# A change to a kernel

A Trainium2 kernel in Tile. Each change is traced through the code before it is run; then its result is given, and at the end why.

## The inputs

From the reference program:

~~~python
kernel_name = 'mk_adj_preln_d4_adj_256_f066d0'
~~~

The reference program's inputs, by name, type and shape:

~~~text
x: float32 [128, 64, 256]
adj: float32 [64, 64]
L0_gnn_Wg0: float32 [256, 256]
L0_gnn_bg0: float32 [256]
L0_gnn_Wg1: float32 [256, 256]
L0_gnn_bg1: float32 [256]
L0_gnn_Wih: float32 [4, 1024, 256]
L0_gnn_Whh: float32 [4, 1024, 256]
L0_gnn_bih: float32 [4, 1024]
L0_gnn_bhh: float32 [4, 1024]
L1_gnn_W1: float32 [512, 256]
L1_gnn_b1: float32 [512]
L1_gnn_g1: float32 [512]
L1_gnn_be1: float32 [512]
L1_gnn_W2: float32 [256, 512]
L1_gnn_b2: float32 [256]
L1_gnn_g2: float32 [256]
L1_gnn_be2: float32 [256]
L2_gnn_W: float32 [3, 256, 256]
L2_gnn_bias: float32 [256]
L3_gnn_Wqkv: float32 [256, 768]
L3_gnn_Wo: float32 [256, 256]
~~~

## The kernel

This version passes the check below. Parts that the changes do not touch are left out, as marked.

~~~python
from contextlib import ExitStack
import concourse.bass as bass
import concourse.tile as tile
from concourse import mybir
from concourse.bass import ts
from concourse.masks import make_identity
from concourse._compat import with_exitstack
F32 = mybir.dt.float32
AF = mybir.ActivationFunctionType
ALU = mybir.AluOpType
AX = mybir.AxisListType
P = 128
# ... lines 13 to 15 left out
def kernel_body(ctx: ExitStack, tc: tile.TileContext, a: dict, out: bass.AP):
# ... lines 17 to 21 left out
    SUP = 512
# ... lines 23 to 38 left out
    const = ctx.enter_context(tc.tile_pool(name="const", bufs=1))
# ... lines 40 to 52 left out
    def new_banks(**n):
        for scope, _ in reversed(list(banks.values())):
            scope.close()
        banks.clear()
        for name, bufs in n.items():
            scope = ExitStack()
            banks[name] = scope, scope.enter_context(tc.tile_pool(
                name=name, bufs=bufs, space=bass.MemoryType.PSUM, reuse_waits="tile"))
    def bank(pool="psum"):
        return banks[pool][1].tile([P, 512], F32, tag="ps", name="ps")
    new_banks(psum=8)
# ... lines 64 to 119 left out
    def row_sums():
        nc.vector.reduce_sum(rs_col, adj_bd, axis=AX.X)
        nc.vector.tensor_scalar_mul(rsb, con["bg0"], rs_col)
        ps = bank()
# ... lines 124 to 155 left out
    def normalize(dd):
        ps = bank()
        nc.tensor.matmul(ps[:, :P], ones, dd, start=True, stop=True)
        nc.vector.scalar_tensor_tensor(ahT, ahT, deg[:, 3:4], ps[:, :P], op0=ALU.mult, op1=ALU.mult)
    def bcast_q(t):
        return t[:, None, :].to_broadcast([P, Q, t.shape[1]])
    def norm_of(pool, src):
# ... lines 163 to 170 left out
        nc.vector.scalar_tensor_tensor(rn[:, 1, :], mv[:, :, 0], -1.0, rn[:, 0, :],
                                       op0=ALU.mult, op1=ALU.mult)
        return rn
    def normalize_relu(h, src, rn):
        for q in range(Q):
            nc.scalar.activation(h[:, q, :], src[:, q, :], AF.Relu,
                                 bias=rn[:, 1, q : q + 1], scale=rn[:, 0, q : q + 1])
# ... lines 178 to 182 left out
    def aggregate(pool, h, mT, tag, bufs=None):
        g = pool.tile([P, KC, SUP], F32, tag=tag, name=tag, bufs=bufs)
        for c in range(KC):
            p_ = bank()
# ... lines 187 to 190 left out
    def to_token_major(src, add, dst):
        for q2 in range(0, Q, 2):
            p_ = bank().rearrange("p (q d) -> p q d", q=2)
# ... lines 194 to 196 left out
            nc.vector.tensor_add(dst[:, q2 : q2 + 2, :], add[:, q2 : q2 + 2, :], p_)
# ... lines 198 to 254 left out
    ROUND, HALF = 10.0, SUP // 2
    with tc.tile_pool(name="pa", bufs=2) as pa, tc.tile_pool(name="pax", bufs=3) as pax:
        events, wih0, made = [], [], []
        def graph_part(s):
            t0, v = ROUND * s, {}
            def at(t, fn, *args):
                events.append((t0 + t, len(events), fn, args))
# ... lines 262 to 278 left out
            def shift(qs):
                nc.vector.scalar_tensor_tensor(v["rn"][:, 1, qs], v["mv"][:, qs, 0], -1.0,
                                               v["rn"][:, 0, qs], op0=ALU.mult, op1=ALU.mult)
            def relu(q):
                nc.scalar.activation(v["h"][:, q, :], v["xt"][:, q, :], AF.Relu,
                                     bias=v["rn"][:, 1, q : q + 1], scale=v["rn"][:, 0, q : q + 1])
            def aggregate0(g, h, c):
                if c == 0:
                    v[g] = pa.tile([P, KC, SUP], F32, tag=g, name=g)
                p_ = v["p", g, c] = bank()
# ... lines 289 to 293 left out
            def weigh(k):
                p_ = v["W", k] = bank().rearrange("p (q d) -> p q d", q=2)
# ... lines 296 to 307 left out
            def g_(c, n):
                return v["g1"][:, c, ts(n, HALF)]
            def sums(k):
                if k == 0:
                    v["t"] = pa.tile([P, 4, HALF], F32, tag="t", name="t")
# ... lines 313 to 315 left out
            def product(name, j):
                new = ("q", name) not in v
                if new:
                    v["q", name] = bank()[:, :HALF]
# ... lines 320 to 322 left out
            def begun(o, n, name):
                if name == "c":
                    v["h2"] = pa.tile([P, KC, SUP], F32, tag="h2", name="h2")
                nc.vector.scalar_tensor_tensor(
                    v["h2"][:, o, ts(n, HALF)].rearrange("p (q n) -> p q n", q=2),
                    rs_row[:, None, :].to_broadcast([P, 2, P]), con["bg1"][:, o : o + 1],
                    v["q", name].rearrange("p (q n) -> p q n", q=2), op0=ALU.mult, op1=ALU.add)
            def add(o, n, name):
                h2 = v["h2"][:, o, ts(n, HALF)]
                nc.vector.tensor_add(h2, h2, v["q", name])
            def direct(o):
                p_ = bank()
# ... lines 335 to 339 left out
                nc.vector.scalar_tensor_tensor(
                    v["h2"][:, o, :].rearrange("p (q n) -> p q n", q=Q), bcast_q(rs_row),
                    con["bg1"][:, o : o + 1], p_.rearrange("p (q n) -> p q n", q=Q),
                    op0=ALU.mult, op1=ALU.add)
# ... lines 344 to 392 left out
            at(late + 0.9, add, 0, 0, "a")
            at(late + 2.3, begun, 1, 1, "b")
            at(late + 2.7, begun, 0, 1, "a")
            at(late + 4.0, add, 0, 1, "b")
            at(late + 4.4, add, 1, 1, "a")
# ... lines 398 to 422 left out
        for _, _, fn, args in sorted(events, key=lambda e: e[:2]):
            fn(*args)
# ... lines 425 to 434 left out
    class First:
        def __init__(self, s, pool="psum"):
# ... lines 437 to 440 left out
        def turn(self, k):
# ... lines 442 to 444 left out
            v["T", k] = bank(self.pool).rearrange("p (q d) -> p q d", q=2)
# ... lines 446 to 473 left out
        def relu(self, q):
            v = self.v
            nc.scalar.activation(v["h"][:, q, :], v["xt"][:, q, :], AF.Relu,
                                 bias=v["rn"][:, 1, q : q + 1], scale=v["rn"][:, 0, q : q + 1])
        def agg(self, c):
# ... lines 479 to 481 left out
            v["p", c] = bank(self.pool)
# ... lines 483 to 492 left out
    def at(t, fn, *args):
        events.append((t, len(events), fn, args))
# ... lines 495 to 522 left out
    def gate(t0, st, j, l, w, gi, fn):
# ... lines 524 to 526 left out
        def product(bank_, k):
            if bank_ not in r:
                r[bank_] = bank()
            first_ = (bank_, k) in (("a", 1), ("b", 5), ("c", 2))
# ... lines 531 to 533 left out
            nc.tensor.matmul(wide(p_[:, :N]), wih[0][:, OF[k], gi, :], x_,
                             start=first_, stop=(j == 0), skip_group_check=True)
# ... lines 536 to 545 left out
        def act(n, hc, bank_=None):
            m = gi * KC + hc
            to = r["G"][:, :, hc, :N] if n is None else slot(n, hc)
            nc.scalar.activation(to, r[bank_][:, :N] if bank_ else to, fn,
                                 bias=lbias[:, l, m : m + 1])
        def add(n, hc, bank_):
# ... lines 552 to 559 left out
        at(t0 + 3.1, add, 0, 0, "c")
        at(t0 + 4, copy, nc.vector.tensor_copy, 1, 1, "b")
        at(t0 + 6, copy, nc.scalar.copy, 1, 0, "a")
        at(t0 + 10, add, 1, 1, "a")
        at(t0 + 11, act, 1, 1)
        at(t0 + 12, add, 1, 0, "b")
# ... lines 566 to 568 left out
    def both(fn, st, *tiles):
        def one(n):
            fn(*((t["G"] if isinstance(t, dict) and "G" in t else st["c"])[:, n, :, : st["N"]]
# ... lines 572 to 575 left out
    def step(t0, st, j, last, l, w, short_next):
# ... lines 577 to 582 left out
        for name, gi, fn in GATES:
            if j or name != "f":
                g[name], end[name] = gate(t, st, j, l, w, gi, fn)
# ... lines 586 to 664 left out
    def begin(s, t_load, t_turn=None, t_stats=None, t_relu=None, t_agg=None):
# ... lines 666 to 683 left out
        for when, fn in ((t_load, f.load), (t_turn, turned), (t_stats, stats), (t_relu, relus), (t_agg, aggs)):
            if when:
                at(t + when, fn)
# ... lines 687 to 695 left out
    for _, _, fn, args in sorted(events, key=lambda e: e[:2]):
        fn(*args)
    lstm.close()
    def bn_coeffs(name, co, stats, c):
# ... lines 700 to 702 left out
        scale, shift, v = (co[:, k, c : c + 1] for k in range(3))
        nc.gpsimd.tensor_add(v, mv[:, 1:2], eps)
        nc.gpsimd.tensor_tensor(v, v, mhalf[:, :1], ALU.pow)
        nc.gpsimd.tensor_mul(scale, v, prm[:, 1, c : c + 1])
        nc.gpsimd.tensor_mul(shift, mv[:, 0:1], scale)
        nc.gpsimd.tensor_sub(shift, prm[:, 2, c : c + 1], shift)
    co1 = const.tile([P, 3, HC], F32, tag="co1", name="co1")
    co2 = const.tile([P, 3, KC], F32, tag="co2", name="co2")
    spare = ctx.enter_context(tc.tile_pool(name="spare", bufs=1, reuse_waits="tile"))
    hbuf = [spare.tile([P, KC, GRP], F32, tag="hS", name="hS"), *hT]
    with tc.tile_pool(name="pz", bufs=1, reuse_waits="tile") as pz:
# ... lines 714 to 721 left out
        new_banks(gates=5, rest=3)
# ... lines 723 to 725 left out
        def at(t, fn, *args):
            events.append((t, len(events), fn, args))
        def half(i, g):
            t0, r = GATE * (2 * i + g), {}
            z = {(n, o): zslot(2 * i + n, 2 * g + o) for n in range(2) for o in range(2)}
            def product(name, j):
                new = name not in r
                if new:
                    r[name] = bank("gates")
# ... lines 735 to 740 left out
            def evict(n, o, name):
                m = 2 * g + o
                nc.scalar.activation(z[n, o], r[name], AF.Identity, bias=con["bn1"][:, 0, m : m + 1])
            def add(n, o, name):
# ... lines 745 to 756 left out
            for t, fn, n, o, name in (((2.6, evict, 0, 0, "a"), (3.3, add, 0, 0, "c"),
                                       (3.45, evict, 1, 1, "b"), (4.35, evict, 1, 0, "a"),
                                       (5.2, add, 1, 0, "b"), (6.02, add, 1, 1, "a"),
                                       (late_a + 0.9, evict, 0, 1, "a")) if end else
                                      ((2.75, evict, 0, 0, "a"), (3.5, add, 0, 0, "c"),
                                       (4.5, evict, 1, 1, "b"), (5.35, evict, 1, 0, "a"),
                                       (7.1, add, 1, 0, "b"), (7.95, add, 1, 1, "a"),
                                       (GATE + 1.9, evict, 0, 1, "a"))):
                at(t0 + t, fn, n, o, name)
# ... lines 766 to 800 left out
        def second_product(i):
# ... lines 802 to 806 left out
            def relu(n, c, shared=False):
                if shared:
                    nc.vector.tensor_scalar(z(n, c), z(n, c), co1[:, 0, c : c + 1],
                                            co1[:, 1, c : c + 1], op0=ALU.mult, op1=ALU.add)
                    nc.vector.tensor_scalar_max(z(n, c), z(n, c), 0.0)
                else:
                    nc.scalar.activation(z(n, c), z(n, c), AF.Relu, bias=co1[:, 1, c : c + 1],
                                         scale=co1[:, 0, c : c + 1])
# ... lines 815 to 833 left out
            def product(name, j, ks=(0, 1)):
                new = name not in banks
                if new:
                    banks[name] = bank("gates" if i % 2 else "rest")
# ... lines 838 to 843 left out
            def evict(to, o, name):
                nc.scalar.activation(to, banks[name], AF.Identity, bias=con["bn2"][:, 0, o : o + 1])
            def add(to, src, name):
# ... lines 847 to 851 left out
            def at(t, fn, *args):
                events.append((t0 + slot * t, len(events), fn, args))
            def at_us(t, fn, *args):
                events.append((B + t, len(events), fn, args))
            if i < 2:
# ... lines 857 to 877 left out
                at_us((20.1, 25.6)[i], evict, y(0, 0), 0, "a")
                at_us((20.85, 26.2)[i], add, y(0, 0), y(0, 0), "c")
                at_us((22.6, 26.9)[i], stats, 0, 0)
                at_us((22.1, 26.8)[i], evict, y(1, 1), 1, "b")
                at_us((22.8, 30.1)[i], lambda: evict(sum_of("T2", 0), 0, "a"))
                at(7 if i == 0 else 5, product, "a", 6)
            else:
                for k, (n, c) in enumerate(((0, 1), (0, 3), (0, 0), (0, 2), (1, 0), (1, 2), (1, 1), (1, 3))):
                    at(-4 + 0.5 * k if i == 2 else (-6.3, -5.8, -5.3, -4.4, -3.9, -3.4, -2.4, -1.9)[k],
                       relu, n, c)
                for k, engine in enumerate((nc.vector, nc.gpsimd)):
                    for name, t in (("T1", -0.7 if i == 2 else -2.8), ("T3", 0.1), ("T2", 0.6), ("T4", 1.6)):
                        at(t, sums, name, k, engine)
                for t, name, j in ((0, "c", 2), (1, "a", 1), (3, "b", 5), (5, "a", 6)):
                    at(t, product, name, j)
                at(2.2, evict, y(0, 0), 0, "a")
                at(3.1, add, y(0, 0), y(0, 0), "c")
                at(3.6, stats, 0, 0)
                at(4, evict, y(1, 1), 1, "b")
                at(6, lambda: evict(sum_of("T2", 0), 0, "a"))
            for t, name, j in ((9, "a", 7), (11, "b", 3), (13, "a", 4)):
                at(t, product, name, j)
            at(10, lambda: add(y(1, 1), y(1, 1), "a"))
            at(10.5, stats, 1, 1)
            at(12, lambda: add(y(1, 0), sum_of("T2", 0), "b"))
            at(12.5, stats, 1, 0)
            at(14.2, lambda: evict(y(0, 1), 1, "a"))
            at(15, stats, 0, 1)
            if i == NS // 2 - 1:
                for c in range(KC):
                    at((12.7, 15.1)[c], bn_coeffs, "bn2", co2, st2, c)
        def emit(until):
            now = [e for e in events if e[0] < until]
            events[:] = [e for e in events if e[0] >= until]
            for _, _, fn, args in sorted(now, key=lambda e: e[:2]):
                fn(*args)
        for i in range(NS // 2):
            second_product(i)
        emit(B + 18.0)
        front.close()
        last.close()
        late = ctx.enter_context(tc.tile_pool(name="late", bufs=1, side="right", reuse_waits="tile"))
        adj4 = load_const("adj4", parts_d, [P, 4, P], late)
        adj3, smask = adj4[:, 0:3, :], adj4[:, 3, :]
        wl2 = late.tile([P, 7, 3, P], F32, tag="wl2", name="wl2")
        for o in range(2):
            for c in range(2):
                nc.sync.dma_start(wl2[:, 2 * o + c], a["W"].rearrange(
                    "m (c p) (o n) -> o c p m n", c=2, o=2)[o, c])
        bl2 = row_bcast("bl2", a["bias"], D, late)
        wqk = late.tile([P, KC, D], F32, tag="wqk", name="wqk")
        aqk = late.tile([P, 7, P], F32, tag="aqk", name="aqk")
        wvo = late.tile([P, KC, D], F32, tag="wvo", name="wvo")
        wqkv = weight("wqkv", a["Wqkv"], late)
        wo = weight("wo", a["Wo"], late)
        for k in range(4):
            if k != 2:
                at(B + 60 + 5.16 * k, weight_sum, wl2, k)
        with tc.tile_pool(name="tp", bufs=2, reuse_waits="tile") as tp_:
            tp.append(tp_)
            emit(1e9)
        new_banks(psum=8)
        wT = late.tile([P, 3 * KC, D], F32, tag="wT", name="wT")
        for k in range(3):
            p_ = bank().rearrange("p (d c) -> p d c", d=KC)
            for d in range(KC):
                for c in range(KC):
                    nc.tensor.transpose(p_[:, d, ts(c, P)], wqkv[:, c, ts(k * KC + d, P)], ident)
            nc.scalar.copy(wT[:, k * KC : (k + 1) * KC, :], p_)
        def weight_product(left, right, to):
            p_ = bank().rearrange("p (c m) -> p c m", c=KC)
            for c in range(KC):
                for d in range(KC):
                    nc.tensor.matmul(p_[:, c, :], wT[:, left * KC + d, ts(c, P)], right[:, d, :],
                                     start=(d == 0), stop=(d == KC - 1))
            nc.scalar.copy(to, p_)
        weight_product(0, wT[:, KC : 2 * KC, :], wqk)
        def qk_weights(k):
            if k < 4:
                o, c = divmod(k, 2)
# ... lines 958 to 964 stand in the diff
            tc.tile_pool(name="pc1", bufs=1, reuse_waits="tile") as pc1:
        events = []
        def rest(s, at, only_pair, t_T, t_n, t_G, t_W, t_sums, t_Y, t_relu3, t_h, t_QH, t_S, t_soft, t_E, t_O, end):
            first_, v = s == 0, {}
            y = [yslot(s, c) for c in range(KC)]
            def two(p_):
                return p_.rearrange("p (q d) -> p q d", q=2)
            def q2s(k):
                return slice(2 * k, 2 * k + 2)
            def load():
# ... lines 975 to 986 stand in the diff
                    v["T2"] = [two(bank()) for _ in range(2)]
                for q in range(Q):
                    nc.tensor.transpose(v["T2"][q // 2][:, q % 2, ts(c, P)], y[c][:, ts(q, P)], ident)
            def turn(k):
                if k == 0:
                    v["x2"] = pc.tile([P, Q, D], F32, tag="x2", name="x2", bufs=3)
                v["T"] = two(bank())
                for q in range(2):
                    for c in range(KC):
                        nc.tensor.transpose(v["T"][:, q, ts(c, P)], y[c][:, ts(2 * k + q, P)], ident)
            def turned(k):
                nc.vector.tensor_add(v["x2"][:, q2s(k)], v["x1"][:, q2s(k)], v["T2"][k] if first_ else v["T"])
            def norm(src, tag, halves, t_rows, t_relu):
                def new():
                    v["st"] = pc.tile([P, Q, 6], F32, tag="ln_st", name="ln_st", bufs=4)
                    v["mv"] = pc.tile([P, Q, 2], F32, tag="ln_mv", name="ln_mv", bufs=4)
                    v["rn"] = pc.tile([P, 2, Q], F32, tag="ln_rn", name="ln_rn", bufs=4)
                    v[tag] = pc.tile([P, Q, D], F32, tag=tag, name=tag)
                def stats(q):
                    nc.vector.bn_stats(v["st"][:, q, :], v[src][:, q, :])
                    nc.vector.bn_aggr(v["mv"][:, q, :], v["st"][:, q, :])
                def root(qs):
                    rn, nm = v["rn"][:, 0, qs], v["rn"][:, 1, qs]
                    nc.vector.tensor_scalar_add(rn, v["mv"][:, qs, 1], EPS)
                    nc.vector.tensor_scalar_mul(nm, v["mv"][:, qs, 0], -1.0)
                    nc.gpsimd.tensor_tensor(rn, rn, mhalf[:, : qs.stop - qs.start], ALU.pow)
                    nc.gpsimd.tensor_mul(nm, nm, rn)
                def relu(q):
                    nc.scalar.activation(v[tag][:, q, :], v[src][:, q, :], AF.Relu,
                                         bias=v["rn"][:, 1, q : q + 1], scale=v["rn"][:, 0, q : q + 1])
                at(min(t_rows) - 0.01, new)
                for q in range(Q):
                    at(t_rows[q // 2] + 0.6 * (q % 2), stats, q)
                for k, qs in enumerate((q2s(0), q2s(1)) if halves else (slice(0, Q),)):
                    at(t_relu[k] - 1.5, root, qs)
                    for q in range(qs.start, qs.stop):
                        at(t_relu[k] + 0.6 * (q - qs.start), relu, q)
            def biased(q):
                nc.gpsimd.tensor_add(v["x2"][:, q, :], v["x2"][:, q, :], bl2)
            def graphs3(c, k):
                if "ag" not in v:
                    v["ag"] = pc.tile([P, KC, 3, SUP], F32, tag="ag3", name="ag3")
                half = [bank()[:, : 6 * T].rearrange("p (q k n) -> p q k n", q=2, k=3)
                        for _ in range(2)]
                for q in range(2):
                    for b in range(2):
                        r = slice(b * T, (b + 1) * T)
                        nc.tensor.matmul(half[b][:, q], v["h2"][r, 2 * k + q, ts(c, P)], adj3[r, :, r],
                                         start=True, stop=True)
                for b in range(2):
                    copy = nc.vector.tensor_copy if b else nc.scalar.copy
                    to = v["ag"][:, c, :, 2 * k * P : (2 * k + 2) * P]
                    copy(to.rearrange("p k (q n) -> p q k n", q=2)[:, :, :, b * T : (b + 1) * T], half[b])
            def g_(c, n):
                return v["ag"][:, c, :, ts(n, HALF)]
            def gsum(k):
                if k == 0:
                    v["t2"] = late.tile([P, 3 * KC, D], F32, tag="wT", name="tg")
                t1, t2 = v["t2"][:, 0:3], v["t2"][:, 3:6]
                if k == 0:
                    nc.gpsimd.tensor_sub(t1, g_(0, 1), g_(0, 0))
                elif k == 1:
                    nc.gpsimd.tensor_sub(g_(0, 1), g_(1, 1), g_(0, 1))
                elif k == 2:
                    nc.gpsimd.tensor_add(t2, g_(0, 1), g_(0, 0))
                else:
                    nc.gpsimd.tensor_sub(g_(1, 0), g_(1, 0), t2)
# ... lines 1054 to 1060 stand in the diff
                    for m in range(3):
                        nc.tensor.matmul(v["g", name][:, p_, :], x_[:, m, ts(p_, P)], wl2[:, OF[j], m, :],
                                         start=new and p_ == m == 0,
                                         stop=m == 2 and (name, j) in (("a", 4), ("b", 3), ("c", 2)),
                                         skip_group_check=True)
            def gdirect(k, q):
                if q == 0:
                    v["W"] = two(bank())
                for o in range(KC):
                    for c in range(KC):
                        for m in range(3):
                            nc.tensor.matmul(v["W"][:, q, ts(o, P)], v["ag"][:, c, m, ts(2 * k + q, P)],
                                             wl2[:, 2 * o + c, m, :], start=(c == 0 and m == 0),
                                             stop=(c == KC - 1 and m == 2))
                if q:
                    if k == 0:
                        v["x3"] = pc.tile([P, Q, D], F32, tag="x3", name="x3", bufs=4)
                    nc.vector.tensor_add(v["x3"][:, q2s(k)], v["x2"][:, q2s(k)], v["W"])
            def w_(x, o, n):
                return v[x][:, q2s(n), ts(o, P)]
            def gevict(o, n, name):
                if (o, n) == (0, 0):
                    v["x3"] = pc.tile([P, Q, D], F32, tag="x3", name="x3", bufs=4)
                nc.vector.tensor_add(w_("x3", o, n), w_("x2", o, n), v["g", name])
            def gadd(o, n, name):
                nc.vector.tensor_add(w_("x3", o, n), w_("x3", o, n), v["g", name])
            def h3(c):
                if c == 0:
                    v["h3T"] = pc.tile([P, KC, SUP], F32, tag="h3T", name="h3T")
                p_ = bank()
                for q in range(Q):
                    nc.tensor.transpose(p_[:, ts(q, P)], v["h3"][:, q, ts(c, P)], ident)
                v["h", c] = p_
            def h3_copy(c):
                nc.vector.tensor_copy(v["h3T"][:, c, :], v["h", c])
            def b_(c, n):
                return v["h3T"][:, c, ts(n, HALF)]
            def qsum(k):
                if k == 1:
                    v["t"] = sums_of.tile([P, 3, 512], F32, tag="th", name="tq").rearrange(
                        "p k (n c) -> p (k n) c", c=HALF)
                t = v["t"]
                nc.gpsimd.tensor_sub(t[:, k], *(None, (b_(0, 1), b_(0, 0)), (b_(1, 1), t[:, 1]),
                                                (b_(1, 1), b_(0, 1)), (b_(1, 0), t[:, 2]))[k])
            def c_(o, n):
                return v["qk"][:, o, ts(n, HALF)]
# ... lines 1107 to 1113 stand in the diff
                nc.tensor.matmul(v["q", name], aqk[:, OF[j], :], x_, start=new,
                                 stop=(name, j) in (("a", 4), ("b", 3), ("c", 2)), skip_group_check=True)
            def qcopy(o, n, name):
                nc.scalar.copy(c_(o, n), v["q", name])
            def qadd(o, n, name):
                nc.vector.tensor_add(c_(o, n), c_(o, n), v["q", name])
            def qdirect(o):
                if o == 0:
                    v["qk"] = late.tile([P, KC, 3 * D], F32, tag="wqkv", name="qk")[:, :, :SUP]
                p_ = bank()
                for c in range(KC):
                    nc.tensor.matmul(p_, wqk[:, c, ts(o, P)], v["h3T"][:, c, :],
                                     start=(c == 0), stop=(c == KC - 1))
                nc.scalar.copy(v["qk"][:, o, :], p_)
            def hv(q):
                if q == 0:
                    v["hw"] = pc.tile([P, Q, D], F32, tag="hw", name="hw")
                if q % 2 == 0:
                    v["H"] = two(bank())
                for c in range(KC):
                    nc.tensor.matmul(v["H"][:, q % 2, :], v["h3T"][:, c, ts(q, P)], wvo[:, c, :],
                                     start=(c == 0), stop=(c == KC - 1))
            def hv_copy(k):
                nc.scalar.copy(v["hw"][:, q2s(k)], v["H"])
            def scores():
                v["S"] = bank()
                for q in range(Q):
                    for c in range(KC):
                        nc.tensor.matmul(v["S"][:, ts(q, P)], v["qk"][:, c, ts(q, P)],
                                         v["h3T"][:, c, ts(q, P)], start=(c == 0), stop=(c == KC - 1))
            def masked():
                v["sc"] = pc1.tile([P, Q, P], F32, tag="sc", name="sc")
                nc.vector.scalar_tensor_tensor(v["sc"], v["S"].rearrange("p (q n) -> p q n", q=Q),
                                               D ** -0.5, bcast_q(smask), op0=ALU.mult, op1=ALU.add)
            def largest():
                v["mx"] = pc.tile([P, 3, Q], F32, tag="mx", name="mx")
                nc.vector.tensor_reduce(v["mx"][:, 0, :], v["sc"], AX.X, ALU.max, negate=True)
            def exps(q):
                nc.scalar.activation(v["sc"][:, q, :], v["sc"][:, q, :], AF.Exp,
                                     bias=v["mx"][:, 0, q : q + 1], accum_out=v["mx"][:, 1, q : q + 1])
            def turn_e(qs):
                if qs.start == 0:
                    v["eT"] = pc1.tile([P, SUP], F32, tag="eT", name="eT")
                v["E"] = bank()
                for q in range(qs.start, qs.stop):
                    nc.tensor.transpose(v["E"][:, ts(q, P)], v["sc"][:, q, :], ident)
            def turned_e(qs):
                c = slice(qs.start * P, qs.stop * P)
                nc.vector.tensor_copy(v["eT"][:, c], v["E"][:, c])
                nc.vector.reciprocal(v["mx"][:, 2, qs], v["mx"][:, 1, qs])
            def attend(k):
                v["O", k] = two(bank())
                for q in range(2):
                    nc.tensor.matmul(v["O", k][:, q, :], v["eT"][:, ts(2 * k + q, P)],
                                     v["hw"][:, 2 * k + q, :], start=True, stop=True)
            def attended(k):
                for q in range(2 * k, 2 * k + 2):
                    nc.vector.scalar_tensor_tensor(v["x3"][:, q, :], v["O", k][:, q % 2, :],
                                                   v["mx"][:, 2, q : q + 1], v["x3"][:, q, :],
                                                   op0=ALU.mult, op1=ALU.add)
                if end:
                    nc.sync.dma_start(out_r[s, :, q2s(k)], v["x3"][:, q2s(k)])
                elif k:
# ... lines 1177 to 1183 stand in the diff
                else:
                    at(t_T + 0.1 * k, turn, k)
                at(t_T + 0.1 * k + 0.01, turned, k)
            if first_:
                norm("x2", "h2", True, (t_T + 0.455, t_T + 1.8), (t_T + 3.2, t_T + 4.6))
# ... lines 1189 to 1195 stand in the diff
                    at(t_T + 7 + 0.7 * k, biased, k)
            else:
                for t, (name, j) in zip(t_W, (("c", 2), ("a", 1), ("b", 5), ("a", 6), ("b", 3), ("a", 7), ("a", 4))):
# ... lines 1199 to 1208 stand in the diff
            for c in range(KC):
                at(t_h + 0.04 * c, h3, c)
                at(t_h + 0.45 * (c + 1), h3_copy, c)
            if not end:
                for k in range(1, 5):
                    at(t_h + 1.1 + 0.35 * k, qsum, k)
                u = 0.43
                for k, (name, j) in ((0, ("c", 2)), (1, ("a", 1)), (4, ("b", 5)), (5, ("a", 6)),
                                     (8, ("b", 3)), (9, ("a", 7)), (13, ("a", 4))):
# ... lines 1218 to 1225 stand in the diff
                at(t_QH + 10.1 * u, qadd, 1, 1, "a")
                at(t_QH + 10.2 * u, qadd, 0, 1, "b")
                at(t_QH + 14.1 * u, qcopy, 1, 0, "a")
                at(t_QH + 16 * u, hv_copy, 1)
            else:
                for o in range(KC):
                    at(t_QH[0] + 1.7 * o, qdirect, o)
                for q in range(Q):
                    at(t_QH[1 + q], hv, q)
                for k in range(2):
                    at(t_QH[2 + 2 * k] + 0.75, hv_copy, k)
            at(t_S, scores)
            at(t_S + 2, masked)
            at(t_soft, largest)
            for q in range(Q):
                at(t_soft + (0.7 if s % 2 or only_pair == NP - 1 else 2.1) + 0.6 * q, exps, q)
            for k, qs in enumerate((q2s(0), q2s(1)) if end else (slice(0, Q),)):
                at(t_E + 0.2 * k, turn_e, qs)
                at(t_E + 0.2 * k + 0.1, turned_e, qs)
            for k in range(2):
                at(t_O + 0.86 * k, attend, k)
                at(t_O + 0.86 * k + 0.9, attended, k)
        for i in range(NP):
            t0, first_, end = PERIOD * i, i == 0, i == NP - 1
# ... lines 1250 to 1257 stand in the diff
                at(17.0, weight_sum, wl2, 2)
# ... lines 1259 to 1265 stand in the diff
        for _, _, fn, args in sorted(events, key=lambda e: e[:2]):
            fn(*args)
    new_banks()
def kernel(x, adj, L0_gnn_Wg0, L0_gnn_bg0, L0_gnn_Wg1, L0_gnn_bg1, L0_gnn_Wih, L0_gnn_Whh,
           L0_gnn_bih, L0_gnn_bhh, L1_gnn_W1, L1_gnn_b1, L1_gnn_g1, L1_gnn_be1, L1_gnn_W2,
           L1_gnn_b2, L1_gnn_g2, L1_gnn_be2, L2_gnn_W, L2_gnn_bias, L3_gnn_Wqkv, L3_gnn_Wo):
    import numpy as np
    import concourse.bacc as bacc
    from concourse.bass_utils import run_bass_kernel_spmd as run
    def cols(v):
        v = np.asarray(v)
        v = v.reshape(*v.shape[:-1], -1, P)
        return np.moveaxis(v, -1, 0)
    laid = {
        "x": x, "adj": adj, "adjT": np.asarray(adj).T,
        "Wg0": L0_gnn_Wg0, "bg0": L0_gnn_bg0, "Wg1": L0_gnn_Wg1, "bg1": cols(L0_gnn_bg1),
        "WihT": np.asarray(L0_gnn_Wih).transpose(0, 2, 1),
        "WhhT": np.asarray(L0_gnn_Whh).transpose(0, 2, 1),
        "bih": cols(L0_gnn_bih), "bhh": cols(L0_gnn_bhh),
        "W1T": np.asarray(L1_gnn_W1).T, "W2T": np.asarray(L1_gnn_W2).T,
        "bn1": cols(np.stack([L1_gnn_b1, L1_gnn_g1, L1_gnn_be1])),
        "bn2": cols(np.stack([L1_gnn_b2, L1_gnn_g2, L1_gnn_be2])),
        "W": L2_gnn_W, "bias": L2_gnn_bias, "Wqkv": L3_gnn_Wqkv, "Wo": L3_gnn_Wo,
    }
    nc = bacc.Bacc("TRN2", target_bir_lowering=False, num_devices=1)
    arrays, aps = {}, {}
    for name, v in laid.items():
        v = np.ascontiguousarray(v)
        arrays[f"in_{name}_dram"] = v
        aps[name] = nc.dram_tensor(f"in_{name}_dram", v.shape, mybir.dt.from_np(v.dtype),
                                   kind="ExternalInput").ap()
    out = nc.dram_tensor("out_dram", x.shape, F32, kind="ExternalOutput").ap()
    with tile.TileContext(nc) as tc:
        kernel_body(tc, aps, out)
    r = run(nc, [arrays], core_ids=[0])
    return r.results[0]["out_dram"]
~~~

## The check

Each version is built for the chip and then run in the instruction-level simulator with its race detector on. The run must end, and the outputs must be finite and agree with the reference within bounds. A version can fail by a data race, a semaphore race, a deadlock, NaN or inf, wrong values, a read of memory that it has not written, or a refusal by the build. The simulator fills memory that was never written with NaN and refuses most reads of bytes that still belong to an earlier tile. Tile gives a tile its slot at its first write; tiles of one tag take their slots in the order in which the code first writes them, while other ready work may be reordered; a deadlock over slots is found when the kernel is built.

## Change 1, to the kernel above

~~~diff
--- before.py
+++ after.py
@@ -958,7 +958,7 @@
                 nc.gpsimd.tensor_copy(aqk[:, 2 * o + c, :], wqk[:, c, ts(o, P)])
             else:
                 weight_sum(aqk, k - 4)
-    new_banks(abc=3, psum=5)
+    new_banks(a=2, bc=1, psum=5)
     PERIOD, HALF = 52.5, SUP // 2
     NP = NS // 2
     with tc.tile_pool(name="pc", bufs=2, reuse_waits="tile") as pc, \
@@ -975,12 +975,12 @@
                 v["x1"] = pc.tile([P, Q, D], F32, tag="x1", name="x1")
                 nc.sync.dma_start(v["x1"], x1d[s])
             def affine(c):
-                if s == 1:
-                    nc.scalar.activation(y[c], y[c], AF.Identity, bias=co2[:, 1, c : c + 1],
-                                         scale=co2[:, 0, c : c + 1])
+                if first_:
+                    nc.vector.tensor_scalar(y[c], y[c], co2[:, 0, c : c + 1], co2[:, 1, c : c + 1],
+                                            op0=ALU.mult, op1=ALU.add)
                     return
-                nc.vector.tensor_scalar(y[c], y[c], co2[:, 0, c : c + 1], co2[:, 1, c : c + 1],
-                                        op0=ALU.mult, op1=ALU.add)
+                nc.scalar.activation(y[c], y[c], AF.Identity, bias=co2[:, 1, c : c + 1],
+                                     scale=co2[:, 0, c : c + 1])
             def turn_chunk(c):
                 if c == 0:
                     v["x2"] = pc.tile([P, Q, D], F32, tag="x2", name="x2", bufs=3)
@@ -1054,7 +1054,7 @@
             def gproduct(name, j):
                 new = ("g", name) not in v
                 if new:
-                    v["g", name] = two(bank("abc")[:, :HALF])
+                    v["g", name] = two(bank("a" if name == "a" else "bc")[:, :HALF])
                 x_ = (g_(0, 0), g_(1, 0), g_(1, 1), g_(1, 0), v["t2"][:, 0:3] if j == 5 else None,
                       v["t2"][:, 3:6] if j == 6 else None, g_(0, 1))[j - 1]
                 for p_ in range(2):
@@ -1107,7 +1107,7 @@
             def qproduct(name, j):
                 new = ("q", name) not in v
                 if new:
-                    v["q", name] = bank("abc")[:, :HALF]
+                    v["q", name] = bank("a" if name == "a" else "bc")[:, :HALF]
                 if "qk" not in v:
                     v["qk"] = late.tile([P, KC, 3 * D], F32, tag="wqkv", name="qk")[:, :, :SUP]
                 x_ = (b_(0, 0), b_(1, 0), b_(1, 1), *(v["t"][:, k] for k in (4, 1, 2, 3)))[j - 1]
@@ -1177,7 +1177,7 @@
                     nc.sync.dma_start(out_r[s], v["x3"])
             at(t_T - 8, load)
             for c in range(KC):
-                at(t_T - (2 if first_ else 4.8 if s == 1 else 9 if s % 2 else 16.5) + (0.6 if s != 1 else 0.1) * c, affine, c)
+                at(t_T - (2 if first_ else 4.8 if s == 1 else 11 if s % 2 else 19) + (0.9 if s != 1 else 0.1) * c, affine, c)
             for k in range(2):
                 if first_:
                     at(t_T - (2 - k) * 0.05, turn_chunk, k)
@@ -1189,7 +1189,7 @@
             else:
                 norm("x2", "h2", False, (t_n, t_n + 1.2), (t_n + (4.1 if s == 1 else 14.7 if s % 2 else 7.5),))
             for k in range(4):
-                at(t_G + 0.8 * k, graphs3, *((k % 2, k // 2) if first_ else (k // 2, k % 2)))
+                at(t_G + (1.3 if s % 2 and s > 1 else 0.8) * k, graphs3, *((k % 2, k // 2) if first_ else (k // 2, k % 2)))
             if first_:
                 for k in range(4):
                     at(t_W[k], gdirect, k // 2, k % 2)
@@ -1199,10 +1199,9 @@
                     at(t, gproduct, name, j)
                 for q in range(Q):
                     at(t_n + (19.8 if s % 2 and s > 1 else 10.5) + 0.7 * q, biased, q)
-                for t, fn, *args in ((1, gevict, 0, 0, "a"), (2, gevict, 1, 1, "b"), (3, gevict, 0, 1, "a"),
+                for t, fn, *args in ((0, gevict, 0, 0, "c"), (1, gadd, 0, 0, "a"), (2, gevict, 1, 1, "b"), (3, gevict, 0, 1, "a"),
                                      (6, gevict, 1, 0, "a"), (4, gadd, 0, 1, "b"), (5, gadd, 1, 1, "a")):
                     at(t_W[t] + 1.35, fn, *args)
-                at(t_W[1] + 1.8, gadd, 0, 0, "c")
                 for k in range(4):
                     at(t_sums[k], gsum, k)
             norm("x3", "h3", False, t_Y, (t_relu3,))
@@ -1218,8 +1217,8 @@
                     at(t_QH + k * u, qproduct, name, j)
                 for q, k in enumerate((2, 6, 10, 14)):
                     at(t_QH + k * u, hv, q)
-                at(t_QH + 2 * u, qcopy, 0, 0, "a")
-                at(t_QH + 3 * u, qadd, 0, 0, "c")
+                at(t_QH + 1.1 * u, qcopy, 0, 0, "c")
+                at(t_QH + 3 * u, qadd, 0, 0, "a")
                 at(t_QH + 5.1 * u, qcopy, 1, 1, "b")
                 at(t_QH + 6.1 * u, qcopy, 0, 1, "a")
                 at(t_QH + 8 * u, hv_copy, 0)
@@ -1250,8 +1249,8 @@
             def at(t, fn, *args, t0=t0):
                 events.append((t0 + t, len(events), fn, args))
             rest(2 * i, at, i, -8.6 if first_ else -14.5, -12.5, 0,
-                 (7.0, 9.6, 12.2, 14.8) if first_ else (7.0, 8.3, 9.6, 10.9, 12.2, 13.5, 16.1),
-                 (3.3, 5.2, 7.1, 9.0), (12.5, 17.5) if first_ else (17.9, 15.3), 21.3, 24.6, 31.4, 40.0, 42.7,
+                 (7.0, 9.6, 12.2, 14.8) if first_ else (7.0, 8.3, 9.6, 10.9, 12.2, 13.5, 16.8),
+                 (3.3, 5.2, 7.1, 9.0), (12.5, 17.5) if first_ else (18.3, 15.3), 21.3, 24.6, 31.4, 40.0, 42.7,
                  46.3 if end else 48.46, 50.4 if end else 50.85, False)
             if first_:
                 at(-7.6, weight_product, 2, wo, wvo)
@@ -1259,7 +1258,7 @@
                 for k in range(8):
                     at(4 + 0.5 * k, qk_weights, k)
             rest(2 * i + 1, at, i, -3.0 if first_ else -43.5, 1.5 if first_ else -41.6,
-                 12.3 if first_ else 3.5, (17.85, 19.6, 20.9, 22.2, 23.5, 24.8, 29.65),
+                 12.3 if first_ else 7.9, (17.85, 19.6, 20.9, 22.2, 23.5, 24.8, 29.65),
                  (16.0, 17.0, 18.0, 22.0) if first_ else (12.3, 14.2, 16.1, 22.0), (32.0, 31.2), 35.3, 39.1,
                  (42.0, 45.4, 48.7, 49.6, 52.1) if end else 42.0, 46.7 if end else 48.9,
                  49.5 if end else 59.5, 53.0 if end else 67.35, 53.8 if end else 79.5, end)
~~~

### Trace

1. Hunks in order.
 - `new_banks(a=2, bc=1, psum=5)` replaces `abc=3, psum=5`, repartitioning the PSUM pools.
 - `affine`: s=0 uses VectorE and every other s uses ScalarE, on `y[c]` and `co2`.
 - `gproduct` and `qproduct`: name "a" draws from pool `a`, while "b" and "c" draw from pool `bc`.
 - Affine times become -11 / -19, with step 0.9.
 - `graphs3` spacing becomes 1.3 for odd s>1.
 - `gevict` takes "c" first and `gadd` then takes "a".
 - The q path does the same with `qcopy` "c" and `qadd` "a".
 - Even `t_W[6]` becomes 16.8 and even `t_Y[0]` becomes 18.3.
 - Odd `t_G` becomes 7.9.

2. Banks. Each tile is `[P, 512]` F32, 2048 bytes per partition, which is one bank. 2+1+5 = 8 banks, all that PSUM has, as 3+5 did. Pool names: `bank()` indexes `banks[pool]`, so a remaining `bank("abc")` would raise a KeyError. From `new_banks` on, the printed and diff lines name only "a", "bc" and the default. `weight_product`, run later at -7.6, uses `bank()`, and "psum" still exists.

3. Does the single `bc` slot deadlock in the g path? Order of products: `("c", 2), ("a", 1), ("b", 5), ("a", 6), ("b", 3), ("a", 7), ("a", 4)`.
 - Even, i≥1: c is written at 7.0 and its only reader `gevict, 0, 0, "c"` comes at 8.35. b's first write is at 9.6, and b is read at 10.95 and 13.55.
 - Odd: c at 17.85, read at 19.2; b at 20.9, read at 22.25 and 24.85.
 
 In both, c's last reader is emitted before b's first write. The reader needs x2 and an x3 slot, neither of which hangs on b. With the old order, `gadd c` stood at `t_W[1] + 1.8` = 10.1 for even s, so the move only widens the gap.

4. Does the slot clash across paths and samples? `bc` occupancy by time in a period:
 - even g 7.0 to 13.55
 - odd g 17.85 to 24.85
 - even q 31.4 to 31.4+10.2·0.43 = 35.8
 - odd q 42.0 to 46.4
 - next even g 59.5
 
 None of these overlap. For i=0 the even g path is `gdirect` on `psum`, and for the end sample the q path is `qdirect` on `psum`. Pool `a` is held 8.3 to 18.15, 19.6 to 31.0, 31.83 to about 37.4, and 42.43 to about 48.0. One slot is live at a time and two are available.

5. The q path in detail, u=0.43: c is written at 0 and copied at 1.1u; a starts at 1u; `qadd, 0, 0, "a"` is at 3u; b starts at 4u; a's next accumulation, j=6, is at 5u. c's reader precedes b's first write. The add of a precedes j=6, so it reads only j=1, as required. `qcopy` now writes `c_(0,0)` before `qadd` reads it.

6. Does the swapped g evacuation read an unwritten x3? `gevict` creates x3 `if (o, n) == (0, 0)`, and the c evict is now the first of all at `t_W[0] + 1.35`. It writes block (0,0) as x2+c. `gadd` at `t_W[1] + 1.35` then adds a: even 9.65, before a's j=6 at 10.9; odd 20.95, before 22.2. The partial sum therefore holds j=1 alone, and x2+c+a equals the former value apart from rounding. The remaining tuples keep their indices. The single PSUM input of each VectorE add is legal.

7. x2 is now read earlier. `biased` runs at `t_n + 10.5 + 0.7 * q`: even -2.0 to 0.1, against 8.35; s=1 12.0 to 14.1, against 19.2; odd s>1 from -21.8. Every bias add is emitted before the first evict, so no block misses `bl2`.

8. Accumulation bits. `start=new and p_ == m == 0` clears the bank once on the first matmul of each tile; the p_=1 half then finds clear bits and overwrites, as the Trainium skill's PSUM page states for a matmul without `first_mm`. When b takes c's bank, its own first matmul has start. c is fully read and never accumulated again, so the clear hits nothing live. The a tiles have their own banks, so b's start cannot clear a's bits.

9. Statistics of x3, even s. The last block is `gevict, 1, 0, "a"` at 16.8+1.35 = 18.15, covering q 0 and 1. `t_Y[0]` = 18.3 puts stats(0) at 18.3 and stats(1) at 18.9, both after it. q 2 and 3 are read at 15.3 and 15.9, after `gadd 1,1,"a"` at 14.85. `root` is at 21.3-1.5 = 19.8, after all four. With 17.9 kept, stats(0) would have preceded the evict, so the pair of constants matches.

10. Odd `graphs3`, s>1: 7.9, 9.2, 10.5, 11.8, mapped to (c,k) = (0,0), (0,1), (1,0), (1,1). `gsum(0)` is at 12.3 and reads `g_(0, ·)`; `gsum(1)` at 14.2 reads `g_(1,1)`. All four chunks are emitted before. For s=1 the times are 12.3 to 14.7, against sums from 16.0. Both h2 halves exist well before, since relu is at -41.6+14.7 = -26.9.

11. Longer h2 life, two slots: odd(i) is last read at 11.8. The first writes in order are odd(i) -26.9, even(i) -5.0, odd(i+1) 25.6, even(i+1) 47.5. even(i) is last read at 2.4 and odd(i) at 11.8, so both slots are free before 25.6: odd(i+1) takes one and even(i+1) the other. At the start, s=3 at 25.6 takes s=0's slot, whose last read is 2.4. The `ag3` pair: even 0 to 16.8, odd 7.9 to 29.65, next even 52.5; two suffice.

12. x2 and x3 slots. x2, three slots: odd(i) until 31.0, even(i) until 18.15, odd(i+1) from 9.0; the next, even(i+1), comes at 38. x3, four slots: even 8.35 to 52.6, odd 19.2 to 81.3, next even 60.85, next odd 71.7; three are live at most. Both hold.

13. `psum` at the moved times: each `graphs3` takes two banks and reads both before returning. Near 9.0 `turn`/`turned` hold one bank and release it at 9.01 and 9.11. `S` of the previous odd was read at 50.9 and `E` starts at 14.85. Five banks are not approached.

14. `affine` on ScalarE: Identity with `co2[:, 0]` as scale and `co2[:, 1]` as bias is y·scale+shift, the same function as the two-op `tensor_scalar`. `[P,1]` F32 pointer operands are allowed by the Trainium skill's ScalarE page. Earliest use: s=3 at 52.5-54.5 = -2.0; co2 and the y data come from the earlier list, flushed by `emit(1e9)` first. Even s has affine at -33.5 and -32.6, before `turn` at -14.5; odd s at -54.5, before -43.5. `yslot` is left out; the move is earlier only and Tile orders the accesses by history.

15. Weighing: no wait cycle, stale read or wrong partial sum appears. The riskiest new access is b's first matmul into c's only bank, closed by `(0, gevict, 0, 0, "c")` at `t_W[0] + 1.35`, ahead of `t_W[2]`, and by `qcopy` at 1.1u ahead of 4u. What remains is the unseen slot bookkeeping of the scheduler. The forecast is a pass.

Verdict before the run: it passes the check (chance of passing: 90 in 100).

### Result

The version passed the check.

## Why change 1 passed

A near version read memory that it had not written, or went out of bounds:

~~~text
RuntimeError: Attempt to read data for sbuf tensor x3_7747 (id: 738) accessed memory that's potentially conflicting with
  - z13_5631 (line 719, id: 566)
~~~

From that version to this one:

~~~diff
--- before.py
+++ after.py
@@ -1251,5 +1251,5 @@
             rest(2 * i, at, i, -8.6 if first_ else -14.5, -12.5, 0,
                  (7.0, 9.6, 12.2, 14.8) if first_ else (7.0, 8.3, 9.6, 10.9, 12.2, 13.5, 16.8),
-                 (3.3, 5.2, 7.1, 9.0), (12.5, 17.5) if first_ else (17.9, 15.3), 21.3, 24.6, 31.4, 40.0, 42.7,
+                 (3.3, 5.2, 7.1, 9.0), (12.5, 17.5) if first_ else (18.3, 15.3), 21.3, 24.6, 31.4, 40.0, 42.7,
                  46.3 if end else 48.46, 50.4 if end else 50.85, False)
             if first_:
~~~

The easiest break is the even sample's last x3 block. The change moves `t_W[6]` from 16.1 to 16.8, so `gevict, 1, 0, "a"` comes at 16.8 + 1.35 = 18.15. It writes q 0 and 1, columns of o=1. `stats(0)` reads all of q 0 at `t_Y[0]`. Events are emitted in time order, and Tile orders a read only after writes already emitted. With `18.3` the read follows the write.

The near version kept 17.9 beside 16.8. That is the only differing line. Its `stats(0)` was emitted 0.25 before the evict and read a partly written tile; the simulator named `x3_7747` against `z13_5631`. The message does not name the instruction, but the differing line moves only `stats(0)` and `stats(1)`, and `stats(1)` at 17.9 + 0.6 = 18.5 still follows the evict, so `stats(0)` is the reader. In the old kernel 16.1 + 1.35 = 17.45 lay before 17.9.

The other risk is the single `bc` slot. b can take it only after c's last reader, and the code order agrees. `(0, gevict, 0, 0, "c")` gives 8.35 against b's 9.6 (odd: 19.2 against 20.9), and `qcopy` of "c" at 1.1u precedes b at 4u. The first x3 write is now c's evict, before `gadd` of "a" at 9.65. These rules come from the code and the stated slot behaviour.

On a chip. No chip run of this version is shown, and a pass in the simulator leaves that open.

The trace in hindsight. The forecast was right. Step 9 decided it, and even named the near version's fault: 17.9 precedes 18.15. Steps 3 and 5 closed the `bc` slot.

Step 3 is false in "only widens the gap": there was no gap. The old `gadd` of "c" at 8.3 + 1.8 = 10.1 came after b's first write at 9.6 (odd: 21.4 after 20.9). With one slot and the old order, b's first write would have waited for a reader emitted after it; that combination is not run.

Step 14 is false in "Earliest use: s=3 at 52.5-54.5 = -2.0": s=0 uses `co2` at -8.6 - 2 = -10.6 and s=1 at -7.8. The conclusion stands, because `emit(1e9)` precedes all of them. Its "the move is earlier only" is false too: the step of 0.9 moves the second affine of s=0 later, from `t_T` - 1.4 to `t_T` - 1.1. That is harmless, since it still precedes `turn_chunk` at `t_T` - 0.1 and `t_T` - 0.05.

Step 14's ordering of y rested on the left-out `yslot`; the pass settles it for the simulator, with step 15's doubt about slots.

To carry over. When a timed list delays a tile's last write, recompute every later reader's time against it; when two accumulators come to share one PSUM slot, check that the first one's last reader is emitted before the second one's first write.
